# A change to a kernel

A Trainium2 kernel in Tile. Each change is traced through the code before it is run; then its result is given, and at the end why.

## The inputs

From the reference program:

~~~python
kernel_name = 'mk_cond_resid_d1_seqx_r2_c37050'
_drawn_inputs = setup_inputs
def setup_inputs(seed: int=0):
    np.random.seed(seed)
    _w = jnp.asarray
    def _rec_inputs():
        import jax
        import jax.numpy as jnp
        _rk = jax.random.key(seed)
        x = 7.22e-05 + 1 * jax.random.normal(jax.random.fold_in(_rk, 1), (8, 512, 1024), jnp.float32)
        _lenS = 512 - jax.random.randint(jax.random.fold_in(_rk, 7), (8,), 0, max(1, 512 // 4) + 1, jnp.int32)
        _lenS2 = 512 - jax.random.randint(jax.random.fold_in(_rk, 8), (8,), 0, max(1, 512 // 4) + 1, jnp.int32)
        cond_2048 = jax.random.bernoulli(jax.random.fold_in(_rk, 11), 0.5063, (8, 1024)).astype(jnp.float32)
        return (x, cond_2048)
    x, cond_2048 = _rec_inputs()
    def _L0_cond_setup():
        import jax, jax.numpy as jnp
        import numpy as np
        NH = 8
        NEG = -1e+30
        key = jax.random.key(seed)
        k1, k2, k3, k4 = jax.random.split(key, 4)
        B, D, T = (4, 512, 1024)
        x = jax.random.normal(k1, (B, D, T), dtype=jnp.float32)
        mask = jax.random.randint(k2, (B, T), 0, 2).astype(jnp.float32)
        lim = float(np.sqrt(6.0 / (D + D)))
        Wq = jax.random.uniform(k3, (D, D), dtype=jnp.float32, minval=-lim, maxval=lim)
        Wo = jax.random.uniform(k4, (D, D), dtype=jnp.float32, minval=-lim, maxval=lim)
        return {'x': x, 'mask': mask, 'Wq': Wq, 'Wo': Wo}
    _L0_cond_all = _L0_cond_setup()
    _L0_cond_in = {k: v for k, v in _L0_cond_all.items() if k in ('Wq', 'Wo')}
    del _L0_cond_all
    return {'x': x, 'cond_2048': cond_2048, 'L0_cond_Wq': _L0_cond_in['Wq'], 'L0_cond_Wo': _L0_cond_in['Wo']}
def setup_inputs(seed=0):
    import zlib
    import numpy as np
    out = dict(_drawn_inputs(seed))
    spreads = {}
    factors = {}
    for name, (base, spread) in spreads.items():
        noise = np.random.default_rng([zlib.crc32(name.encode()), seed]).standard_normal(out[name].shape)
        drawn = base * np.exp(spread * noise) if base else spread * noise
        out[name] = jnp.asarray(drawn.astype(out[name].dtype))
    for name, factor in factors.items():
        out[name] = (out[name] * factor).astype(out[name].dtype)
    return out
~~~

## The kernel

This version passes the check below. Parts that the changes do not touch are left out, as marked.

~~~python
import math
from collections import deque
from contextlib import ExitStack
import concourse.bass as bass
import concourse.tile as tile
from concourse import mybir
from concourse.masks import make_identity
from concourse._compat import with_exitstack
F32 = mybir.dt.float32
I32 = mybir.dt.int32
AF = mybir.ActivationFunctionType
ALU = mybir.AluOpType
AX = mybir.AxisListType
PSUM = bass.MemoryType.PSUM
DRAM = bass.MemoryType.DRAM
NH = 8
NEG = -1e30
# ... lines 18 to 23 stand in the diff
    B, D, T = x.shape
    P = 128
    DK = D // NH
    SCALE = 1.0 / math.sqrt(DK)
    ND = D // P
    NT = T // P
    NB = 512
    NN = T // NB
    G = NB // P
    A = P // Q
    sb = ctx.enter_context(tc.tile_pool(name="gsb", bufs=2))
    ps = ctx.enter_context(tc.tile_pool(name="gps", bufs=2, space=PSUM))
    dr = ctx.enter_context(tc.tile_pool(name="gdr", bufs=2, space=DRAM))
    def bank(name):
        return ps.tile([P, NB], F32, tag="t", name=name, bufs=4)
    xs, cqs, ncs, npens = {}, {}, {}, {}
    def load_batch(b):
        xs[b] = []
        for c in range(ND):
            xt = sb.tile([P, T], F32, tag="x", name=f"x_{b}_{c}", bufs=ND)
            nc.sync.dma_start(xt, x[b, c * P : (c + 1) * P, :])
            xs[b].append(xt)
    def load_mask(b):
        cq = sb.tile([P, NT], F32, tag="cq", name=f"cq_{b}")
        with nc.allow_non_contiguous_dma(reason="a column of the mask"):
            nc.sync.dma_start(cq, mask[b].rearrange("(t p) -> p t", p=P))
        n = sb.tile([P, NB], F32, tag="nc", name=f"nc_{b}")
        for r in range(2):
            nc.sync.dma_start(
                n[r * DK : (r + 1) * DK, :],
                mask[b, r * NB : (r + 1) * NB].partition_broadcast(DK),
            )
        nc.gpsimd.tensor_scalar(n, n, -SCALE, None, ALU.mult)
        npen = sb.tile([P, T], F32, tag="npen", name=f"npen_{b}")
        nc.sync.dma_start(npen, mask[b].partition_broadcast(P))
        nc.gpsimd.tensor_scalar(npen, npen, -1.0, NEG, ALU.add, ALU.mult)
        cqs[b], ncs[b], npens[b] = cq, n, npen
    q2s, k2s, v4s = {}, {}, {}
    def prep_tasks(b, pr):
        nm = f"{b}_{pr}"
        qT = sb.tile([P, T], F32, tag="qT", name=f"qT_{nm}", bufs=1)
        def project(n):
            cols = slice(n * NB, (n + 1) * NB)
            pq = bank(f"pq_{nm}_{n}")
            for dc in range(ND):
                nc.tensor.matmul(
                    pq,
                    wqT[:, dc, pr * P : (pr + 1) * P],
                    xs[b][dc][:, cols],
                    start=(dc == 0),
                    stop=(dc == ND - 1),
                )
            nc.scalar.copy(qT[:, cols], pq)
            if n < NN - 1:
                return
            for h in range(2):
                rows = slice(h * DK, (h + 1) * DK)
                q2 = sb.tile([P, T], F32, tag="q2", name=f"q2_{nm}_{h}", bufs=3)
                nc.sync.dma_start(q2[0:DK, :], qT[rows, :])
                nc.sync.dma_start(q2[DK:P, 0:NB], qT[rows, NB:T])
                nc.sync.dma_start(q2[DK:P, NB:T], qT[rows, 0:NB])
                k2 = sb.tile([P, NB], F32, tag="k2", name=f"k2_{nm}_{h}", bufs=3)
                nc.gpsimd.tensor_tensor(k2, q2[:, 0:NB], ncs[b], ALU.mult)
                q2s[b, pr, h], k2s[b, pr, h] = q2, k2
        def values():
            v = sb.tile([P, T], F32, tag="v", name=f"v_{nm}", bufs=1)
            nc.vector.transpose(
                v.rearrange("p (j b) -> p b j", j=Q), qT.rearrange("p (b j) -> p b j", j=Q)
            )
            vds[b, pr] = dr.tile([P, T], F32, tag="vd", name=f"vd_{nm}", bufs=3)
            nc.sync.dma_start(vds[b, pr], v)
        return [lambda n=n: project(n) for n in range(NN)] + [values]
    vds = {}
    def spread(b, pr, h):
        if (b, pr) not in vds:
            return
        v4 = sb.tile([P, DK, T // Q], F32, tag="v4", name=f"v4_{b}_{pr}_{h}", bufs=2)
        for a in range(A):
            nc.sync.dma_start(
                v4[a * Q : (a + 1) * Q, :, :].rearrange("i (d j) b -> i d (j b)", d=2),
                vds[b, pr][h * DK : (h + 1) * DK, :].rearrange("(d i) n -> i d n", i=Q),
            )
        v4s[b, pr, h] = v4
    es, rs, sums, ris, tes, rbs, cTs, avs = {}, {}, {}, {}, {}, {}, {}, {}
    def scores(u):
        b, pr, h, c = u
        nm = "%d_%d_%d_%d" % u
        q2, k2 = q2s[b, pr, h], k2s[b, pr, h]
        s = ps.tile([P, T], F32, tag="s", name=f"s_{nm}")
        for r in range(2):
            at = (c * P + r * NB) % T
            nc.tensor.matmul(
                s[:, r * NB : (r + 1) * NB],
                q2[r * DK : (r + 1) * DK, at : at + P],
                k2[r * DK : (r + 1) * DK, :],
                start=True,
                stop=True,
            )
        if c == 0:
            sums[b, pr, h] = sb.tile([P, NT], F32, tag="sum", name=f"sum_{nm}")
            rs[b, pr, h] = sb.tile([P, T // Q, NT, Q], F32, tag="r", name=f"r_{nm}")
        e = sb.tile([P, T], F32, tag="e", name=f"e_{nm}", bufs=3)
        least = sb.tile([P, 1], F32, tag="least", name=f"least_{nm}", bufs=4)
        nc.vector.tensor_tensor_reduce(
            e, s, npens[b], cqs[b][:, c : c + 1], BIG, ALU.add, ALU.min, least
        )
        nc.scalar.activation(
            e, e, AF.Exp, bias=least, scale=-1.0, accum_out=sums[b, pr, h][:, c : c + 1]
        )
        es[u] = e
    def turn(u):
        b, pr, h, c = u
        nc.vector.transpose(
            rs[b, pr, h][:, :, c, :], es.pop(u).rearrange("p (b j) -> p b j", j=Q)
        )
    def invert(head):
        ris[head] = sb.tile([P, NT], F32, tag="ri", name="ri_%d_%d_%d" % head)
        nc.vector.reciprocal(ris[head], sums.pop(head))
    def shares(head):
        b, pr, h = head
        nm = "%d_%d_%d" % head
        ri = ris.pop(head)
        pt = bank(f"pr_{nm}")
# ... lines 147 to 151 left out
        if h == 0:
            rbs[b, pr] = sb.tile([P, T], F32, tag="rb", name=f"rb_{nm}", bufs=1)
# ... lines 154 to 157 left out
    def attend(head, part):
        b, pr, h = head
        nm = "%d_%d_%d" % head
        v4, r = v4s[head], rs[head]
        if part == 0:
            avs[head] = [bank(f"av_{nm}_{a}") for a in range(A)]
        av = avs[head]
# ... lines 165 to 175 left out
        if part == 0:
            return
        rows = slice(h * DK, (h + 1) * DK)
        if h == 0:
            tes[b, pr] = [
                sb.tile([P, NT, A, Q], F32, tag=f"te{m}", name=f"te{m}_{nm}", bufs=1)
                for m in range(2)
            ]
            cTs[b, pr] = [
                sb.tile([P, NB], F32, tag="cT", name=f"cT_{nm}_{n}", bufs=10) for n in range(NN)
            ]
        te = tes[b, pr]
        for a in range(A):
            for m in range(2):
                nc.scalar.copy(
                    te[m][rows, :, a, :],
                    av[a][m * DK : (m + 1) * DK, 0 : NT * Q].rearrange("p (c j) -> p c j", j=Q),
                )
        del avs[head], rs[head]
        flat = [te[m].rearrange("p c a j -> p (c a j)") for m in range(2)]
        for n in range(NN):
            cols = slice(n * NB, (n + 1) * NB)
            nc.gpsimd.tensor_tensor(
                flat[0][rows, cols], flat[0][rows, cols], flat[1][rows, cols], ALU.add
            )
            nc.gpsimd.tensor_tensor(
                cTs[b, pr][n][rows, :], flat[0][rows, cols], rbs[b, pr][rows, cols], ALU.mult
            )
        if h == 1 and pr == ND - 1:
            outs.extend(lambda ec=ec, n=n: output(b, ec, n) for n in range(NN) for ec in range(ND))
    def output(b, ec, n):
        nm = f"{b}_{ec}_{n}"
        cols = slice(n * NB, (n + 1) * NB)
        xr = sb.tile([P, NB], F32, tag="xr", name=f"xr_{nm}")
        nc.sync.dma_start(xr, x[b, ec * P : (ec + 1) * P, cols])
        po = bank(f"po_{nm}")
        for dc in range(ND):
            nc.tensor.matmul(
                po,
                woT[:, dc, ec * P : (ec + 1) * P],
                cTs[b, dc][n],
                start=(dc == 0),
                stop=(dc == ND - 1),
            )
        o = sb.tile([P, NB], F32, tag="o", name=f"o_{nm}")
        nc.scalar.copy(o, po)
        nc.gpsimd.tensor_tensor(o, o, xr, ALU.add)
        nc.gpsimd.dma_start(out[b, ec * P : (ec + 1) * P, cols], o)
    order = [(b, pr) for b in range(B) for pr in range(ND)]
    heads = [(b, pr, h) for b, pr in order for h in range(2)]
    preps, outs = deque(), deque()
    with tc.manual_schedule():
        load_batch(0)
        load_mask(0)
        for task in prep_tasks(*order[0]):
            task()
        for h in range(2):
            spread(*order[0], h)
        last = None
        for i in range(len(heads) + 1):
            head = heads[i] if i < len(heads) else None
            before = heads[i - 1] if i else None
            if head:
                b, pr, h = head
                if h == 0:
                    nxt = order.index((b, pr)) + 1
                    if nxt < len(order):
                        preps.extend(prep_tasks(*order[nxt]))
                elif pr == ND - 2 and b + 1 < B:
                    load_batch(b + 1)
                    load_mask(b + 1)
            for s in range(NT // 2):
                for c in (2 * s, 2 * s + 1):
                    if head:
                        scores((*head, c))
                    if last:
                        turn(last)
                        if last[3] == NT - 1:
                            invert(last[:3])
                    last = (*head, c) if head else None
                if s in (1, 2) and before:
                    attend(before, s - 1)
                    if s == 2 and order.index(before[:2]) + 1 < len(order):
                        spread(*order[order.index(before[:2]) + 1], before[2])
                if s in (0, 3):
                    if preps:
                        preps.popleft()()
                    if outs and not (head and head[2] == 0):
                        outs.popleft()()
                if s == 0 and before:
                    shares(before)
# ... lines 267 to 273 stand in the diff
    DK = D // NH
    SCALE = 1.0 / math.sqrt(DK)
    ND = D // P
    NT = T // P
    NB = 512
    NN = T // NB
# ... lines 280 to 306 stand in the diff
            for d in range(ND):
# ... lines 308 to 325 stand in the diff
            out_offset=bass.IndirectOffsetOnAxis(ap=place[:, b, i : i + 1], axis=0),
            in_=xt,
            in_offset=None,
        )
        if i % G == G - 1:
            for d in range(ND):
# ... lines 332 to 343 stand in the diff
                pt[:, d * n : (d + 1) * n], xin[:n, d * P : (d + 1) * P], ident[:n, :n]
            )
# ... lines 346 to 361 stand in the diff
            nc.tensor.matmul(
                pq[:, :KH],
                wqT[:, d, pr * P : (pr + 1) * P],
                xcs[b][:, d, cols],
                start=(d == 0),
# ... lines 367 to 437 stand in the diff
        for a in range(A):
            nc.sync.dma_start(
                row[:, :, a, :].rearrange("h c j -> (h c) j"), rt[a * Q : a * Q + 2 * NC, :]
            )
        rb = sb.tile([P, W], F32, tag="rb", name=f"rb_{b}_{pr}")
        for h in range(2):
            nc.sync.dma_start(
                rb[h * DK : (h + 1) * DK, :],
# ... lines 446 to 481 stand in the diff
            ods[b] = dr.tile([NK, D], F32, tag="od", name=f"od_{b}")
        po = bank(f"po_{b}_{i}")
        for pr in range(ND):
            nc.tensor.matmul(
                po[:n, :],
                cTs[b, pr][:, i * P : i * P + n],
                woT[:, pr, :],
# ... lines 489 to 580 stand in the diff
    tc: tile.TileContext,
    x: bass.AP,
    mask: bass.AP,
    wq: bass.AP,
    wo: bass.AP,
    out: bass.AP,
):
    nc = tc.nc
    B, D, T = x.shape
    P = 128
    ND = D // P
    NT = T // P
    NB = 512
    const = ctx.enter_context(tc.tile_pool(name="const", bufs=1))
    ident = const.tile([P, P], F32, name="ident")
    make_identity(nc, ident)
    wqT = const.tile([P, ND, D], F32, name="wqT")
    woT = const.tile([P, ND, D], F32, name="woT")
    kept = const.tile([P, B], F32, name="kept")
# ... lines 600 to 605 stand in the diff
        m = sb.tile([P, B, NT], F32, name="m")
        with nc.allow_non_contiguous_dma(reason="the mask by tokens"):
            nc.sync.dma_start(m, mask.rearrange("b (c p) -> p b c", p=P))
        for w, wT, nm in ((wq, wqT, "wq"), (wo, woT, "wo")):
            wn = sb.tile([P, ND, D], F32, name=f"{nm}_n")
            nc.sync.dma_start(wn, w.rearrange("(c p) d -> p c d", p=P))
            for d in range(ND):
                pt = ps.tile([P, NB], F32, tag="t", name=f"{nm}_t{d}")
                for e in range(ND):
                    nc.tensor.transpose(
                        pt[:, e * P : (e + 1) * P], wn[:, e, d * P : (d + 1) * P], ident
                    )
                nc.scalar.copy(wT[:, d, :], pt)
        ones = sb.tile([P, P], F32, name="ones")
        nc.gpsimd.memset(ones, 1.0)
        earlier = sb.tile([P, P], F32, name="earlier")
        nc.gpsimd.affine_select(
            earlier,
            ones,
            pattern=[[1, P]],
            compare_op=ALU.is_gt,
            fill=0.0,
            base=0,
            channel_multiplier=-1,
        )
        token = sb.tile([P, NT], F32, name="token")
        nc.gpsimd.iota(
            token,
            pattern=[[P, NT]],
            base=0,
            channel_multiplier=1,
            allow_small_or_imprecise_dtypes=True,
        )
        cols = m.rearrange("p b c -> p (b c)")
        odd = sb.tile([P, B * NT], F32, name="odd")
        nc.vector.tensor_tensor(odd, cols, cols, ALU.mult)
        nc.vector.tensor_tensor(odd, odd, cols, ALU.not_equal)
        counts = ps.tile([P, 3, B, NT], F32, tag="n", name="counts", bufs=1)
        for i, (left, right) in enumerate(((earlier, cols), (ones, cols), (ones, odd))):
# ... lines 645 to 647 left out
        pos = sb.tile([P, B, NT], F32, name="pos")
        nc.vector.tensor_copy(pos, counts[:, 0, :, :])
        nc.vector.memset(kept, 0.0)
        for c in range(NT):
            nc.vector.tensor_tensor(pos[:, :, c], pos[:, :, c], kept, ALU.add)
            nc.vector.tensor_tensor(kept, kept, counts[:, 1, :, c], ALU.add)
        behind = sb.tile([P, B, NT], F32, name="behind")
        at = sb.tile([P, B, NT], F32, name="at")
        for b in range(B):
            nc.vector.tensor_tensor(behind[:, b, :], token, pos[:, b, :], ALU.subtract)
            nc.vector.tensor_scalar(
                behind[:, b, :], behind[:, b, :], kept[:, b : b + 1], None, ALU.add
            )
        nc.vector.tensor_tensor(at, pos, behind, ALU.subtract)
        nc.vector.tensor_tensor(at, at, m, ALU.mult)
        nc.vector.tensor_tensor(at, at, behind, ALU.add)
        nc.vector.tensor_copy(place, at)
        nc.vector.tensor_scalar(at, pos, float(1 - NK), None, ALU.add)
        nc.vector.tensor_tensor(at, at, m, ALU.mult)
        nc.vector.tensor_scalar(at, at, float(NK - 1), None, ALU.add)
        nc.vector.tensor_copy(origin, at)
        most = sb.tile([P, 2], F32, name="most")
        nc.vector.tensor_reduce(most[:, 0:1], kept, axis=AX.X, op=ALU.max)
        nc.vector.tensor_reduce(
            most[:, 1:2], counts[:, 2, :, :].rearrange("p b c -> p (b c)"), axis=AX.X, op=ALU.add
        )
        nc.vector.tensor_scalar(most[:, 1:2], most[:, 1:2], float(T), None, ALU.mult)
# ... lines 675 to 684 stand in the diff
def kernel(**inputs):
    import numpy as _np
    import concourse.bacc as _bacc
    import concourse.tile as _tile
    from concourse import mybir as _mybir
    from concourse.bass_utils import run_bass_kernel_spmd as _run
    nc = _bacc.Bacc("TRN2", target_bir_lowering=False, num_devices=1)
    arrays, args = {}, []
    for name in _INS:
        a = _np.ascontiguousarray(inputs[name])
        arrays[f"in_{name}_dram"] = a
        args.append(nc.dram_tensor(f"in_{name}_dram", a.shape, _mybir.dt.from_np(a.dtype), kind="ExternalInput").ap())
    for i, (shape, dtype) in enumerate(_OUTS):
        dt = _mybir.dt.from_np(_np.dtype(dtype))
        args.append(nc.dram_tensor(f"out_{i}_dram", shape, dt, kind="ExternalOutput").ap())
    with _tile.TileContext(nc) as tc:
        kernel_body(tc, *args)
    r = _run(nc, [arrays], core_ids=[0])
    got = tuple(r.results[0][f"out_{i}_dram"] for i in range(len(_OUTS)))
    return got[0]
~~~

## The check

Each version is built for the chip and then run in the instruction-level simulator with its race detector on. The run must end, and the outputs must be finite and agree with the reference within bounds. A version can fail by a data race, a semaphore race, a deadlock, NaN or inf, wrong values, a read of memory that it has not written, or a refusal by the build. The simulator fills memory that was never written with NaN and refuses most reads of bytes that still belong to an earlier tile. Tile gives a tile its slot at its first write; tiles of one tag take their slots in the order in which the code first writes them, while other ready work may be reordered; a deadlock over slots is found when the kernel is built.

## Change 1, to the kernel above

~~~diff
--- before.py
+++ after.py
@@ -18,6 +18,7 @@
 BIG = 3.0e38
 Q = 32
 NK = 576
+TINY = 1e-26
 @with_exitstack
 def attention_of_all_tokens(ctx, tc, x, mask, out, ident, wqT, woT):
     nc = tc.nc
@@ -267,7 +268,7 @@
         while outs:
             outs.popleft()()
 @with_exitstack
-def attention_of_kept_tokens(ctx, tc, x, out, ident, wqT, woT, kept, place, origin):
+def attention_of_kept_tokens(ctx, tc, x, out, ident, wqT, woT, kept, place, origin, flag):
     nc = tc.nc
     B, D, T = x.shape
     P = 128
@@ -280,27 +281,46 @@
     G = NB // P
     A = P // Q
     KH = NK // 2
-    KB = NK // Q
     sizes = [min(P, NK - c * P) for c in range(-(-NK // P))]
     NC = len(sizes)
+    LAST = NC - 1
+    assert sizes[LAST] == DK == P // 2
     W = NC * P
     sb = ctx.enter_context(tc.tile_pool(name="fsb", bufs=2))
-    ps = ctx.enter_context(tc.tile_pool(name="fps", bufs=1, space=PSUM))
+    ps = ctx.enter_context(tc.tile_pool(name="fps", bufs=2, space=PSUM))
     dr = ctx.enter_context(tc.tile_pool(name="fdr", bufs=2, space=DRAM))
     keep = ctx.enter_context(tc.tile_pool(name="keep", bufs=1))
     count = keep.tile([P, NK], F32, name="count")
     nc.gpsimd.iota(
         count, pattern=[[1, NK]], base=0, channel_multiplier=0, allow_small_or_imprecise_dtypes=True
     )
+    key = keep.tile([P, NC], F32, name="key")
+    nc.gpsimd.iota(
+        key, pattern=[[P, NC]], base=0, channel_multiplier=1, allow_small_or_imprecise_dtypes=True
+    )
+    nc.vector.tensor_scalar(key[DK:P, LAST:NC], key[DK:P, LAST:NC], float(-DK), None, ALU.add)
+    pads = keep.tile([P, B, NC], F32, name="pads")
+    for b in range(B):
+        nc.vector.tensor_scalar(pads[:, b, :], key, kept[:, b : b + 1], None, ALU.is_ge)
+    pens = keep.tile([P, B, NC], F32, name="pens")
+    nc.vector.tensor_scalar(pens, pads, NEG, None, ALU.mult)
+    halves = keep.tile([P, P], F32, name="halves")
+    for r in range(2):
+        rows = slice(r * DK, (r + 1) * DK)
+        for k in range(2):
+            nc.vector.tensor_copy(halves[rows, k * DK : (k + 1) * DK], ident[rows, rows])
+    nscale = keep.tile([1, P], F32, name="nscale")
+    nc.vector.memset(nscale, -SCALE)
+    low = keep.tile([P, 2, NC], F32, name="low")
+    nc.vector.memset(low, 1.0)
     sums, ris = [], []
     for i in range(2):
         sums.append(keep.tile([P, 2, NC], F32, name=f"sums_{i}"))
         ris.append(keep.tile([P, Q], F32, name=f"ris_{i}"))
-        nc.gpsimd.memset(sums[i], 1.0)
         nc.gpsimd.memset(ris[i], 1.0)
     def bank(name):
-        return ps.tile([P, NB], F32, tag="t", name=name, bufs=4)
-    xs, xbars, xds, xcs, npens = {}, {}, {}, {}, {}
+        return ps.tile([P, NB], F32, tag="t", name=name)
+    xs, xbars, xds, xins, xcs, valids = {}, {}, {}, {}, {}, {}
     def load_batch(b):
         xs[b] = {}
         for r in range(NN):
@@ -308,18 +328,23 @@
                 t = sb.tile([P, NB], F32, tag="x", name=f"x_{b}_{d}_{r}", bufs=NN * ND)
                 nc.sync.dma_start(t, x[b, d * P : (d + 1) * P, r * NB : (r + 1) * NB])
                 xs[b][d, r] = t
-        xbars[b] = sb.tile([P, ND, NN], F32, tag="xbar", name=f"xbar_{b}")
-        npens[b] = sb.tile([P, NK], F32, tag="npen", name=f"npen_{b}")
-        nc.gpsimd.tensor_scalar(
-            npens[b], count, kept[:, b : b + 1], NEG / SCALE, ALU.is_ge, ALU.mult
-        )
-        xds[b] = dr.tile([T, D], F32, tag="xd", name=f"xd_{b}")
+    def queries_of(b):
+        valid = sb.tile([P, NK], F32, tag="valid", name=f"valid_{b}")
+        nc.gpsimd.tensor_scalar(valid, count, kept[:, b : b + 1], None, ALU.is_lt)
+        part = sb.tile([P, KH], F32, tag="part", name=f"part_{b}")
+        for r in range(2):
+            rows = slice(r * DK, (r + 1) * DK)
+            nc.gpsimd.tensor_copy(part[rows, :], valid[rows, r * KH : (r + 1) * KH])
+        valids[b] = valid, part
     def sort(b, i):
         r, at = divmod(i * P, NB)
         pt = bank(f"xt_{b}_{i}")
         for d in range(ND):
             nc.tensor.transpose(pt[:, d * P : (d + 1) * P], xs[b][d, r][:, at : at + P], ident)
-        xt = sb.tile([P, D], F32, tag="xt", name=f"xt_{b}_{i}")
+        if i == 0:
+            xds[b] = dr.tile([T, D], F32, tag="xd", name=f"xd_{b}")
+            xbars[b] = sb.tile([P, ND, NN], F32, tag="xbar", name=f"xbar_{b}")
+        xt = sb.tile([P, D], F32, tag="xt", name=f"xt_{b}_{i}", bufs=4)
         nc.scalar.copy(xt, pt)
         nc.gpsimd.indirect_dma_start(
             out=xds[b],
@@ -332,12 +357,17 @@
                 nc.vector.tensor_reduce(
                     xbars[b][:, d, r : r + 1], xs[b][d, r], axis=AX.X, op=ALU.add
                 )
+    def load_rows(b):
+        xins[b] = []
+        for i, n in enumerate(sizes):
+            xin = sb.tile([P, D], F32, tag="xin", name=f"xin_{b}_{i}", bufs=NC)
+            nc.sync.dma_start(xin[:n, :], xds[b][i * P : i * P + n, :])
+            xins[b].append(xin)
     def collect(b, i):
         n = sizes[i]
         if i == 0:
-            xcs[b] = sb.tile([P, ND, NK], F32, tag="xc", name=f"xc_{b}")
-        xin = sb.tile([P, D], F32, tag="xin", name=f"xin_{b}_{i}", bufs=3)
-        nc.sync.dma_start(xin[:n, :], xds[b][i * P : i * P + n, :])
+            xcs[b] = sb.tile([P, ND, NK], F32, tag="xc", name=f"xc_{b}", bufs=1)
+        xin = xins[b][i]
         pt = bank(f"xc_{b}_{i}")
         for d in range(ND):
             nc.tensor.transpose(
@@ -346,16 +376,17 @@
         nc.scalar.copy(
             xcs[b][:, :, i * P : i * P + n], pt[:, : ND * n].rearrange("p (d n) -> p d n", d=ND)
         )
-        if i == NC - 1:
+        if i == LAST:
             mean = sb.tile([P, ND], F32, tag="mean", name=f"mean_{b}")
             nc.vector.tensor_tensor(mean, xbars[b][:, :, 0], xbars[b][:, :, 1], ALU.add)
             nc.vector.tensor_scalar(xcs[b][:, :, NK - 1], mean, 1.0 / T, None, ALU.mult)
-    qTs, v4s = {}, {}
-    def project(b, pr, hf):
+    qTs, vs, tops, biases = {}, {}, {}, {}
+    def project(pair, hf):
+        b, pr = pair
         nm = f"{b}_{pr}"
         if hf == 0:
-            qTs[b, pr] = sb.tile([P, NK], F32, tag="qT", name=f"qT_{nm}", bufs=3)
-        qT = qTs[b, pr]
+            qTs[pair] = sb.tile([P, W], F32, tag="qT", name=f"qT_{nm}", bufs=4)
+        qT = qTs[pair]
         cols = slice(hf * KH, (hf + 1) * KH)
         pq = bank(f"pq_{nm}_{hf}")
         for d in range(ND):
@@ -367,71 +398,123 @@
                 stop=(d == ND - 1),
             )
         nc.scalar.copy(qT[:, cols], pq[:, :KH])
-        if hf == 0:
-            return
-        v = sb.tile([P, NK], F32, tag="v", name=f"v_{nm}", bufs=1)
-        nc.vector.transpose(
-            v.rearrange("p (j k) -> p k j", j=Q), qT.rearrange("p (k j) -> p k j", j=Q)
-        )
-        vd = dr.tile([P, NK], F32, tag="vd", name=f"vd_{nm}")
-        nc.sync.dma_start(vd, v)
-        v4 = sb.tile([P, 2, DK, KB], F32, tag="v4", name=f"v4_{nm}")
-        for a in range(A):
-            nc.sync.dma_start(
-                v4[a * Q : (a + 1) * Q, :, :, :].rearrange("i h (g j) k -> i (h g) (j k)", j=Q),
-                vd.rearrange("(g i) n -> i g n", i=Q),
-            )
-        v4s[b, pr] = v4
-    es, rs, rbs, cTs = {}, {}, {}, {}
+        if hf == 1:
+            nc.gpsimd.tensor_copy(qT[:, NK:W], qT[:, NK - DK : NK])
+    def values(pair):
+        nm = "%d_%d" % pair
+        qT = qTs[pair]
+        v = sb.tile([P, NC, P], F32, tag="v", name=f"v_{nm}", bufs=4)
+        for at, n in ((0, LAST), (LAST, 1)):
+            pt = bank(f"v_{nm}_{at}")
+            for i in range(n):
+                c = at + i
+                nc.tensor.transpose(
+                    pt[:, i * P : (i + 1) * P], qT[:, c * P : (c + 1) * P], ident
+                )
+            nc.vector.tensor_copy(
+                v[:, at : at + n, :], pt[:, : n * P].rearrange("p (c d) -> p c d", d=P)
+            )
+        vs[pair] = v
+        sq = sb.tile([P, NC, P], F32, tag="sq", name=f"sq_{nm}", bufs=1)
+        nc.gpsimd.tensor_tensor(sq, v, v, ALU.mult)
+        lengths = sb.tile([P, 2 * NC], F32, tag="len", name=f"len_{nm}")
+        nc.vector.tensor_reduce(
+            lengths,
+            sq.rearrange("p c (h d) -> p (c h) d", h=2),
+            axis=AX.X,
+            op=ALU.add,
+        )
+        tops[pair] = sb.tile([P, 1], F32, tag="top", name=f"top_{nm}")
+        nc.vector.tensor_reduce(tops[pair], lengths, axis=AX.X, op=ALU.max)
+    def longest(pair):
+        nm = "%d_%d" % pair
+        pt = bank(f"top_{nm}")
+        nc.tensor.transpose(pt[:1, :P], tops[pair], ident)
+        tops[pair] = sb.tile([1, 1], F32, tag="top1", name=f"top1_{nm}")
+        nc.vector.tensor_reduce(tops[pair], pt[:1, :P], axis=AX.X, op=ALU.max)
+    def bias_of(pair):
+        b, pr = pair
+        pt = bank(f"bias_{b}_{pr}")
+        nc.tensor.matmul(pt[:, 0:1], nscale, tops.pop(pair), start=True, stop=True)
+        m = sb.tile([P, 1], F32, tag="m", name=f"m_{b}_{pr}")
+        nc.vector.tensor_copy(m, pt[:, 0:1])
+        biases[pair] = sb.tile([P, NC], F32, tag="bias", name=f"bias_{b}_{pr}")
+        nc.vector.tensor_scalar(biases[pair], pens[:, b, :], m, None, ALU.add)
+    es, avs, rbs, cTs = {}, {}, {}, {}
     def scores(pair, c):
+        qT, nm = qTs[pair], "%d_%d_%d" % (*pair, c)
+        heads = [slice(h * DK, (h + 1) * DK) for h in range(2)]
+        keys = slice(c * P, c * P + sizes[c])
+        if c < LAST:
+            e = sb.tile([P, 2, 2, KH], F32, tag="e", name=f"e_{nm}", bufs=6)
+        else:
+            e = sb.tile([P, 1, 2, KH], F32, tag="el", name=f"el_{nm}")
+            s = ps.tile([P, 2, NB], F32, tag="s", name=f"s_{nm}")
+        for hf in range(2):
+            queries = slice(hf * KH, (hf + 1) * KH)
+            to = slice(0, P)
+            if c < LAST:
+                s = ps.tile([P, 2, NB], F32, tag="s", name=f"s_{nm}_{hf}")
+            else:
+                to = slice(hf * DK, (hf + 1) * DK)
+            for h in range(2):
+                nc.tensor.matmul(
+                    s[to, h, :KH], qT[heads[h], keys], qT[heads[h], queries], start=True, stop=True
+                )
+            if c < LAST or hf == 1:
+                nc.scalar.activation(
+                    e[:, hf if c < LAST else 0, :, :],
+                    s[:, :, :KH],
+                    AF.Exp,
+                    bias=biases[pair][:, c : c + 1],
+                    scale=SCALE,
+                )
+        es[pair, c] = e
+    def add_up(pair, c):
         b, pr = pair
-        qT, n = qTs[pair], sizes[c]
-        nm = f"{b}_{pr}_{c}"
-        s = [ps.tile([P, 2, NB], F32, tag=f"s{h}", name=f"s{h}_{nm}") for h in range(2)]
-        for hf in range(2):
-            for h in range(2):
-                rows = slice(h * DK, (h + 1) * DK)
-                nc.tensor.matmul(
-                    s[h][:n, hf, :KH],
-                    qT[rows, c * P : c * P + n],
-                    qT[rows, hf * KH : (hf + 1) * KH],
-                    start=True,
-                    stop=True,
-                )
-        if c == 0:
-            rs[pair] = sb.tile([P, 2, KB, NC, Q], F32, tag="r", name=f"r_{nm}")
-        acc = sums[pr % 2]
+        valid, part = valids[b]
+        e = es[pair, c]
         for h in range(2):
-            e = sb.tile([P, NK], F32, tag="e", name=f"e{h}_{nm}", bufs=5)
-            least = sb.tile([P, 1], F32, tag="least", name=f"least{h}_{nm}", bufs=6)
+            junk = sb.tile([P, NK], F32, tag="junk", name=f"junk_{b}_{pr}_{c}_{h}", bufs=1)
+            n = NK if c < LAST else KH
             nc.vector.tensor_tensor_reduce(
-                e[:n, :].rearrange("p (f k) -> p f k", f=2),
-                s[h][:n, :, :KH],
-                npens[b][:n, :].rearrange("p (f k) -> p f k", f=2),
-                -SCALE,
-                BIG,
+                junk[:, :n].rearrange("p (f k) -> p f k", k=KH),
+                e[:, :, h, :],
+                (valid if c < LAST else part).rearrange("p (f k) -> p f k", k=KH),
+                1.0,
+                0.0,
+                ALU.mult,
                 ALU.add,
-                ALU.min,
-                least[:n, :],
-            )
-            nc.scalar.activation(
-                e[:n, :],
-                e[:n, :],
-                AF.Exp,
-                bias=least[:n, :],
-                scale=-1.0,
-                accum_out=acc[:n, h, c : c + 1],
-            )
-            es[pair, c, h] = e
-    def turn(pair, c, h):
-        n = sizes[c]
-        nc.vector.transpose(
-            rs[pair][:n, h, :, c, :], es.pop((pair, c, h))[:n, :].rearrange("p (k j) -> p k j", j=Q)
-        )
+                sums[pr % 2][:, h, c : c + 1],
+            )
+    def attend(pair):
+        nm = "%d_%d" % pair
+        v = vs.pop(pair)
+        av = ps.tile([P, 2, NB], F32, tag="av", name=f"av_{nm}", bufs=1)
+        for c in range(NC):
+            e = es[pair, c]
+            for hf in range(2):
+                for h in range(2):
+                    head = slice(h * DK, (h + 1) * DK)
+                    keys = slice(0, P) if c < LAST else slice(hf * DK, (hf + 1) * DK)
+                    nc.tensor.matmul(
+                        av[head, hf, :KH],
+                        v[keys, c, head],
+                        e[keys, hf if c < LAST else 0, h, :],
+                        start=(c == 0),
+                        stop=(c == LAST),
+                    )
+        avs[pair] = av
     def invert(pair):
         b, pr = pair
-        ri = ris[pr % 2]
-        nc.vector.reciprocal(ri[:, : 2 * NC], sums[pr % 2].rearrange("p h c -> p (h c)"))
+        acc, ri = sums[pr % 2], ris[pr % 2]
+        pt = bank(f"half_{b}_{pr}")
+        nc.tensor.matmul(pt[:, 0:2], halves, acc[:, :, LAST], start=True, stop=True)
+        nc.vector.tensor_copy(acc[:, :, LAST], pt[:, 0:2])
+        for h in range(2):
+            nc.vector.tensor_tensor(acc[:, h, :], acc[:, h, :], pads[:, b, :], ALU.add)
+        nc.vector.tensor_tensor(low, low, acc, ALU.min)
+        nc.vector.reciprocal(ri[:, : 2 * NC], acc.rearrange("p h c -> p (h c)"))
         rt = sb.tile([P, Q], F32, tag="rt", name=f"rt_{b}_{pr}")
         nc.vector.transpose(rt, ri)
         row = dr.tile([2, NC, A, Q], F32, tag="row", name=f"row_{b}_{pr}")
@@ -446,36 +529,19 @@
                 row[h].rearrange("c a j -> (c a j)").partition_broadcast(DK),
             )
         rbs[pair] = rb
-    def attend(pair):
-        b, pr = pair
-        v4, r = v4s.pop(pair), rs.pop(pair)
-        av = [bank(f"av_{b}_{pr}_{a}") for a in range(A)]
-        chunks = [sum(n > a * Q for n in sizes) for a in range(A)]
-        for k in range(KB):
-            for h in range(2):
-                for a in range(A):
-                    quad = slice(a * Q, (a + 1) * Q)
-                    nc.tensor.matmul(
-                        av[a][h * DK : (h + 1) * DK, : chunks[a] * Q],
-                        v4[quad, h, :, k],
-                        r[quad, h, k, : chunks[a], :].rearrange("p c j -> p (c j)"),
-                        start=(k == 0),
-                        stop=(k == KB - 1),
-                    )
-        cT = sb.tile([P, W], F32, tag="cT", name=f"cT_{b}_{pr}", bufs=ND + 3)
-        rb4 = rbs.pop(pair).rearrange("p (c a j) -> p c a j", a=A, j=Q)
-        cT4 = cT.rearrange("p (c a j) -> p c a j", a=A, j=Q)
-        for a in range(A):
-            m = chunks[a]
-            nc.vector.tensor_tensor(
-                cT4[:, :m, a, :],
-                av[a][:, : m * Q].rearrange("p (c j) -> p c j", j=Q),
-                rb4[:, :m, a, :],
-                ALU.mult,
-            )
+    def contexts(pair):
+        cT = sb.tile([P, NK], F32, tag="cT", name="cT_%d_%d" % pair, bufs=ND + 3)
+        av, rb = avs.pop(pair), rbs.pop(pair)
+        nc.vector.tensor_tensor(
+            cT.rearrange("p (f k) -> p f k", f=2),
+            av[:, :, :KH],
+            rb[:, :NK].rearrange("p (f k) -> p f k", f=2),
+            ALU.mult,
+        )
         nc.vector.tensor_copy(cT[:, NK - 1 : NK], qTs.pop(pair)[:, NK - 1 : NK])
         cTs[pair] = cT
-    ods, gs = {}, {}
+    ods, gs, xrs = {}, {}, {}
+    stores = [[], []]
     def output(b, i):
         n = sizes[i]
         if i == 0:
@@ -489,92 +555,150 @@
                 start=(pr == 0),
                 stop=(pr == ND - 1),
             )
-        oc = sb.tile([P, D], F32, tag="oc", name=f"oc_{b}_{i}")
+        oc = sb.tile([P, D], F32, tag="oc", name=f"oc_{b}_{i}", bufs=4)
         nc.scalar.copy(oc[:n, :], po[:n, :])
-        nc.sync.dma_start(ods[b][i * P : i * P + n, :], oc[:n, :])
-        if i == NC - 1:
-            gs[b] = {}
-    def fetch(b, i):
-        g = sb.tile([P, D], F32, tag="g", name=f"g_{b}_{i}", bufs=6)
-        nc.gpsimd.indirect_dma_start(
-            out=g,
-            out_offset=None,
-            in_=ods[b],
-            in_offset=bass.IndirectOffsetOnAxis(ap=origin[:, b, i : i + 1], axis=0),
-        )
-        gs[b][i] = g
+        stores[0].append(
+            lambda: nc.sync.dma_start(ods[b][i * P : i * P + n, :], oc[:n, :])
+        )
+    def load_rest(b):
+        for r in range(NN):
+            for d in range(ND):
+                xr = sb.tile([P, NB], F32, tag="xr", name=f"xr_{b}_{r}_{d}", bufs=NN * ND)
+                nc.sync.dma_start(xr, x[b, d * P : (d + 1) * P, r * NB : (r + 1) * NB])
+                xrs[b, r, d] = xr
+    def fetch(b):
+        for i in range(NT):
+            g = sb.tile([P, D], F32, tag="g", name=f"g_{b}_{i}", bufs=NT)
+            nc.gpsimd.indirect_dma_start(
+                out=g,
+                out_offset=None,
+                in_=ods[b],
+                in_offset=bass.IndirectOffsetOnAxis(ap=origin[:, b, i : i + 1], axis=0),
+            )
+            gs[b, i] = g
     def finish(b, r, d):
-        if d == 0:
-            for i in range(r * G, (r + 1) * G):
-                fetch(b, i)
-        xr = sb.tile([P, NB], F32, tag="xr", name=f"xr_{b}_{r}_{d}", bufs=3)
-        cols = slice(r * NB, (r + 1) * NB)
-        nc.sync.dma_start(xr, x[b, d * P : (d + 1) * P, cols])
+        xr = xrs.pop((b, r, d))
         pt = bank(f"o_{b}_{r}_{d}")
         for i in range(G):
             nc.tensor.transpose(
-                pt[:, i * P : (i + 1) * P], gs[b][r * G + i][:, d * P : (d + 1) * P], ident
+                pt[:, i * P : (i + 1) * P], gs[b, r * G + i][:, d * P : (d + 1) * P], ident
             )
         nc.vector.tensor_tensor(xr, pt, xr, ALU.add)
-        nc.sync.dma_start(out[b, d * P : (d + 1) * P, cols], xr)
+        stores[0].append(
+            lambda: nc.sync.dma_start(out[b, d * P : (d + 1) * P, r * NB : (r + 1) * NB], xr)
+        )
+    def issue_stores():
+        for store in stores[1]:
+            store()
+        stores[1] = stores[0]
+        stores[0] = []
     pairs = [(b, pr) for b in range(B) for pr in range(ND)]
-    def tasks_of(b, pr):
-        todo = []
-        if pr < ND - 1:
-            todo += [(1.9, lambda hf=hf: project(b, pr + 1, hf)) for hf in range(2)]
-        elif b + 1 < B:
-            todo += [(1.9, lambda hf=hf: project(b + 1, 0, hf)) for hf in range(2)]
-        if pr < 2 and b + 1 < B:
-            half = range(pr * NT // 2, (pr + 1) * NT // 2)
-            todo += [(0.5, lambda i=i: sort(b + 1, i)) for i in half]
-        if b > 0 and pr < 3:
-            mine = {0: (0, 1), 1: (2, 3), 2: (4,)}[pr]
-            todo += [(3.4, lambda i=i: output(b - 1, i)) for i in mine]
-        if pr == 2 and b + 1 < B:
-            todo += [(0.5, lambda i=i: collect(b + 1, i)) for i in range(NC)]
-        if pr == ND - 1 and b > 0:
-            todo += [(0.5, lambda r=r, d=d: finish(b - 1, r, d)) for r in range(NN) for d in range(ND)]
+    def tasks_of(p):
+        b, pr = pairs[p]
+        front, back, end = [], [], []
+        if p + 2 < len(pairs):
+            ahead = pairs[p + 2]
+            front = [(2.0, lambda hf=hf: project(ahead, hf)) for hf in range(2)]
+            front.append((0.6, lambda: values(ahead)))
+        if b + 1 < B:
+            if pr < 2:
+                mine = range(0, 5) if pr == 0 else range(5, NT)
+                back += [(0.5, lambda i=i: sort(b + 1, i)) for i in mine]
+            if pr == 2:
+                front = [(0.5, lambda i=i: collect(b + 1, i)) for i in range(NC)] + front
+        if b > 0:
+            if pr < 3:
+                mine = {0: (0, 1), 1: (2, 3), 2: (4,)}[pr]
+                (back if pr else end).extend((3.6, lambda i=i: output(b - 1, i)) for i in mine)
+            else:
+                back += [(0.5, lambda r=r, d=d: finish(b - 1, r, d)) for r in range(NN) for d in range(ND)]
+        return mix(front, back) + end
+    def mix(front, back):
+        todo, t = [], [0.0, 0.0]
+        lists = [deque(front), deque(back)]
+        total = [max(0.1, sum(c for c, _ in x)) for x in lists]
+        while lists[0] or lists[1]:
+            k = 0 if lists[0] and (not lists[1] or t[0] / total[0] <= t[1] / total[1]) else 1
+            cost, task = lists[k].popleft()
+            t[k] += cost
+            todo.append((cost, task))
         return todo
     with tc.manual_schedule():
         load_batch(0)
+        queries_of(0)
         for i in range(NT):
             sort(0, i)
+        load_rows(0)
+        load_batch(1)
         for i in range(NC):
             collect(0, i)
-        for hf in range(2):
-            project(0, 0, hf)
-        waiting = []
-        for p in range(len(pairs) + 1):
-            pair = pairs[p] if p < len(pairs) else None
+        for pair in pairs[:2]:
+            for hf in range(2):
+                project(pair, hf)
+            values(pair)
+            longest(pair)
+            bias_of(pair)
+        for p, pair in enumerate(pairs):
+            b, pr = pair
             before = pairs[p - 1] if p else None
-            todo = []
-            if pair:
-                if pair[1] == 0 and pair[0] + 1 < B:
-                    load_batch(pair[0] + 1)
-                todo = tasks_of(*pair)
-            share = sum(t for t, _ in todo) / (NC - 1)
+            todo = tasks_of(p)
+            share = sum(t for t, _ in todo) / NC
             done = 0.0
             for c in range(NC):
-                if pair:
-                    scores(pair, c)
-                for late in waiting:
-                    turn(*late)
-                waiting = [(pair, c, h) for h in range(2)] if pair else []
-                if before and c == 0:
+                scores(pair, c)
+                if c:
+                    add_up(pair, c - 1)
+                if c == 0 and before:
+                    add_up(before, LAST)
                     invert(before)
-                if before and c == 1:
-                    attend(before)
-                if c != 1:
-                    limit = share * (c if c else 1)
-                    while todo and (done < limit - 0.3 or c == NC - 1):
-                        cost, task = todo.pop(0)
-                        task()
-                        done += cost
+                if c == 2 and before:
+                    contexts(before)
+                if 0 < p < len(pairs) - 1:
+                    if c == 0:
+                        longest(pairs[p + 1])
+                    if c == 1:
+                        bias_of(pairs[p + 1])
+                if pr == 0 and c == 1 and b + 1 < B:
+                    queries_of(b + 1)
+                if pr == 2 and c == 0 and b + 1 < B:
+                    load_rows(b + 1)
+                    if b + 2 < B:
+                        load_batch(b + 2)
+                if pr == 2 and c == 3 and b > 0:
+                    load_rest(b - 1)
+                if pr == 3 and c == 0 and b > 0:
+                    fetch(b - 1)
+                while todo and (done < share * (c + 1) - 0.3 or c == LAST):
+                    cost, task = todo.pop(0)
+                    task()
+                    done += cost
+                issue_stores()
+            attend(pair)
+        last = pairs[-1]
+        load_rest(B - 1)
+        add_up(last, LAST)
+        invert(last)
+        worst = sb.tile([P, 1], F32, tag="worst", name="worst")
+        nc.vector.tensor_reduce(worst, low.rearrange("p h c -> p (h c)"), axis=AX.X, op=ALU.min)
+        pt = bank("worst_t")
+        nc.tensor.transpose(pt[:1, :P], worst, ident)
+        one = sb.tile([1, 1], F32, tag="one", name="one")
+        nc.vector.tensor_reduce(one, pt[:1, :P], axis=AX.X, op=ALU.min)
+        nc.vector.tensor_scalar(one, one, TINY, None, ALU.is_lt)
+        nc.vector.tensor_copy(flag, one)
+        contexts(last)
         for i in range(NC):
             output(B - 1, i)
+            issue_stores()
+        issue_stores()
+        issue_stores()
+        fetch(B - 1)
         for r in range(NN):
             for d in range(ND):
                 finish(B - 1, r, d)
+                issue_stores()
+        issue_stores()
+        issue_stores()
 @with_exitstack
 def kernel_body(
     ctx: ExitStack,
@@ -600,6 +724,7 @@
     place = const.tile([P, B, NT], I32, name="place")
     origin = const.tile([P, B, NT], I32, name="origin")
     verdict = const.tile([P, 1], I32, name="verdict")
+    flag = const.tile([1, 1], I32, name="flag")
     with tc.tile_pool(name="start", bufs=1) as sb, tc.tile_pool(
         name="pstart", bufs=2, space=PSUM
     ) as ps:
@@ -675,10 +800,12 @@
         nc.vector.tensor_tensor(most[:, 0:1], most[:, 0:1], most[:, 1:2], ALU.add)
         nc.vector.tensor_scalar(most[:, 0:1], most[:, 0:1], float(2 * T), None, ALU.min)
         nc.vector.tensor_copy(verdict, most[:, 0:1])
+    nc.vector.memset(flag, 1)
     choice = nc.values_load(verdict[0:1, 0:1], min_val=0, max_val=2 * T)
-    with tc.If(choice < NK) as few:
-        attention_of_kept_tokens(tc, x, out, ident, wqT, woT, kept, place, origin)
-    with few.Else():
+    with tc.If(choice < NK):
+        attention_of_kept_tokens(tc, x, out, ident, wqT, woT, kept, place, origin, flag)
+    again = nc.values_load(flag[0:1, 0:1], min_val=0, max_val=1)
+    with tc.If(again > 0):
         attention_of_all_tokens(tc, x, mask, out, ident, wqT, woT)
 _INS = ['x', 'cond_2048', 'L0_cond_Wq', 'L0_cond_Wo']
 _OUTS = [((8, 512, 1024), 'float32')]
~~~

### Trace

1. Hunks in diff order.
 - `TINY`, and a `flag` argument.
 - Pool `fps` goes to bufs=2. New keep tiles: `key`, `pads`, `pens`, `halves`, `nscale`, `low`. The memset of `sums` is removed.
 - `queries_of` makes tags `valid` and `part`. `sort` gets `xt` bufs=4. `load_rows` uses `xin` bufs=5, and `xc` goes to bufs=1.
 - `project` widens `qT` to W=640, bufs=4. `values`, `longest` and `bias_of` are new.
 - `scores` uses `e` (bufs 6) and `el`; `add_up`, `attend` (PSUM `av`), `invert` and `contexts` follow.
 - `output` and `finish` put their stores in `stores`. `load_rest` uses `xr` bufs=8, `fetch` uses `g` bufs=8, and `issue_stores` emits.
 - A new task scheduler, main loop and tail. Two separate `tc.If` blocks replace If/Else.

2. PSUM. Tag `t` takes 2 banks, `s` is [P,2,512] fp32, two banks times 2 buffers = 4, and `av` takes 2. The sum is 8, exactly what exists. SBUF in KiB: x 16, valid 4.5, part 2.25, xt 8, xin 10, xc 9, qT 10, v 10, sq 2.5, e 27, el 4.5, junk 2.25, rb 5, cT 15.75, oc 8, xr 16, g 16, about 167 in all. Keep tiles add about 4 and constants about 17, near 188. The Trainium skill's SBUF page gives about 208 usable, so this closes.

3. Is everything in `sums` written, now that the memset is gone? `add_up` writes `sums[pr % 2][:, h, c : c + 1]` on 128 partitions for c=0..4. For c=4, `el` rows 0-63 hold query half 0 and rows 64-127 half 1, through `to = slice(hf * DK, (hf + 1) * DK)`, both for keys 512..575. `part` holds the matching halves of `valid`. `halves[p,m]` is 1 where p and m agree modulo 64, so the matmul in `invert` adds both halves and duplicates the result. Closed.

4. Is summing over queries legal for a softmax over keys? The keys and queries are both `qT`, so the raw score is symmetric, and `m` is common to the pair. `valid` removes padded positions from the sum; `pens` makes padded key rows exp(-1e30)=0, and adding `pads` turns a zero sum into 1. `key[DK:P, LAST:NC]` becomes 512..575 after subtracting 64. The bias is -SCALE times the largest squared length, so the exponent is at most about zero. Squared lengths are near 64, so sums stay near exp(-10) or above, far from 1e-26. Values close.

5. `qT[:, NK:W]` is read by `values` (c=4, columns 512..639). Its writer is `tensor_copy(qT[:, NK:W], qT[:, NK - DK : NK])` at hf=1. `attend` for c=4 reads v rows `hf*DK` onward with the same `e` rows, which carry half hf. Banks: `av[head, hf]` has one bank per hf and a quadrant pair per head, so `start` at c=0 clears only its own quadrants. In `scores`, row tile h writes only bank h, so the PSUM page's row-tile collision does not arise. Closed.

6. New operands. `longest` transposes [P,1] to `pt[:1, :P]`; `bias_of` multiplies [1,P] by [1,1]. GpSimd touches only SBUF in `queries_of`, in `sq` and in the qT copy. `tensor_tensor_reduce` has two SBUF inputs, both starting at partition 0. `rb[:, :NK]` and the cT width 576 cover every read.

7. Slots in the steady loop.
 - `e`: pair p uses 4, pair p+1 uses slots 5 and 6 at c=0,1, and c=2 follows `attend(p)`. Good.
 - `qT`: p-1, p, p+1 and p+2 are live, four buffers.
 - `av`: `contexts(before)` at c=2 precedes `attend(pair)`.
 - `xc` bufs=1: `collect(b+1)` at pr=2 comes after `project((b,3))` at pr=1.
 - `x`: `load_batch(b+2)` at pr=2 comes after the sorts of b+1.

8. Does `output(b-1, 0)` run before `cTs[b-1,3]` exists? At pr=0 the outputs stand in `end`. The earlier tasks sum to 7.1, share is 14.3/5=2.86, and the limit at c=1 is 5.42, so `end` is not reached before c=2, where `contexts` comes first. For b=7 the sum is 4.6 against a limit of 4.42 (share 2.36), again not reached. Closed.

9. Deferred stores against `fetch`. `fetch(b-1)` at pr=3, c=0 comes before that step's `issue_stores`. Could the store of output 4 still be pending? `mix` puts output 4 second in the pr=2 list (first for b=7), so it runs in an early chunk and its store is issued long before. The tail calls `issue_stores` twice before `fetch(B - 1)`. The closures capture function locals, so no late binding. Closed.

10. Deferred stores against `xr`. In the loop, `load_rest(b-1)` at pr=2, c=3 comes well after the stores of `finish(b-2)`. In the tail, `load_rest(B - 1)` follows the loop directly. Are stores pending there? Last pair, p=31, b=7, pr=3: the list is only the eight `finish(6, r, d)` at 0.5, total 4, share 0.8. Limits are 0.5, 1.3, 2.1 and 2.9, so the counts are 1 (done 0.5), 2 (1.5), 2 (2.5) and 1 (3.0), and at c=4 the remaining 2. The `issue_stores` at c=4 emits the c=3 store, then does `stores[1] = stores[0]`. Two stores, of the xr tiles of `finish(6,1,2)` and `finish(6,1,3)`, are not emitted.

11. `load_rest(7)` now makes eight `xr` tiles with `bufs=NN * ND`=8. Tiles 1 to 6 take slots whose stores stand earlier. Tiles 7 and 8 need the slots of those two old tiles, whose last accessor is the deferred `nc.sync.dma_start(out[...], xr)`. That is emitted only at the `issue_stores()` after `output(B - 1, 0)`, on the same sync queue, behind the loads. The load waits for a release that needs the store, and the store stands behind the load. Could other ready work be reordered so that the store goes first? The region is under `tc.manual_schedule()`, and delaying stores by hand makes sense only if written order is followed. If order is kept, this is a cycle. The printed code does not settle whether the build may hoist the store; that is the doubt.

12. The `flag` path: `nc.vector.memset(flag, 1)` comes before the first If, the copy of 0 or 1 is inside, and the load is after. The writer exists on both paths.

13. Weighing: arithmetic, initialisation, banks and space all close. The one fault found is the tail's `load_rest(B - 1)` ahead of two pending stores of the same tag with all eight slots held. In written order it is certain, and the build would find it as a slot deadlock. The forecast is a deadlock, with a pass possible if the scheduler moves those stores forward.

Verdict before the run: it deadlocks (chance of passing: 36 in 100).

### Result

The version deadlocked.

~~~text
DeadlockException: Deadlock detected!
Tile xr_7_1_2_7106 (needed by I-7107, InstDMACopy from kernel.py::567) is waiting for a slot of tag 'xr' of pool 'fsb' (bufs=8); all of that tag's slots are held by xr_6_1_2_6868, xr_6_1_3_6870, xr_7_0_0_7094, xr_7_0_1_7096, xr_7_0_2_7098, xr_7_0_3_7100, xr_7_1_0_7102, xr_7_1_1_7104.
If the tiles on a line above must be live at the same time, raise bufs= for their tag or give some of them another tag.
  line 827, in kernel: with _tile.TileContext(nc) as tc:
~~~

## Trying a fix

Steps 10 and 11 found this: `xr_7_1_2` is the seventh tail load, and holders `xr_6_1_2` and `xr_6_1_3` are the two tiles with unissued stores. One `issue_stores()` before `load_rest(B - 1)` emits both, so more buffers are unnecessary.

~~~diff
--- before.py
+++ after.py
@@ -676,4 +676,5 @@
             attend(pair)
         last = pairs[-1]
+        issue_stores()
         load_rest(B - 1)
         add_up(last, LAST)
~~~

After the last chunk both stores stand in `stores[1]` and `stores[0]` is empty, so one call writes them ahead of the loads and all eight `xr` slots can be released. No space is added. The tail still issues every output store before `fetch(B - 1)`. The build stopped before simulation, so a hidden race or wrong values in the new softmax remains the main risk; the recounted arithmetic and slots favour a pass. Chance of passing: 80 in 100.

The patched version passed the check.

The pass confirms that writing the two pending stores ahead of the tail loads removes the deadlock, and that nothing behind it fails the check; the patched version was not run on a chip. The patch cures the fault and keeps the deferral elsewhere. It gives up the delay of these two stores, which now stand ahead of all eight loads on the sync queue.

## Why change 1 failed

Under `tc.manual_schedule()` a tile's last access must be written before the first write that needs its slot when both stand on the same engine's queue: the later store is not moved ahead to free it. The rule comes from the stated slot behaviour and the build's message. Before the change, `finish` itself wrote the load, the add and the store of each `xr` tile, so no store was pending when a later tile asked for a slot.

On a chip. The build stops while the instructions are being ordered, so no program exists and nothing reaches a chip.

The trace in hindsight. The forecast of a deadlock was right, and steps 10 and 11 decided it; both hold. The doubt left open in step 11, whether the build may hoist the store, is settled: it did not. The checks on banks, space, `sums` and values are consistent with the pass of the patched version, which keeps all of those lines.

To carry over. When a change defers stores into a list flushed by later calls, count the entries still pending at each point, in the loop or after it, where tiles of the same tag are first written. Under `tc.manual_schedule()`, where their last accesses stand behind the new tiles' first writes on the same engine's queue, the tiles whose stores are pending and the other tiles of the tag that are live at that point must together fit in `bufs`.
